# A change to a kernel

A Trainium2 kernel in Tile for eight cores. Each change is traced through the code before it is run; then its result is given, and at the end why.

## The inputs

From the reference program:

~~~python
kernel_name = 'mk_prb_d2_jaxref_r8_2739e7'
~~~

The reference program's inputs, by name, type and shape, before any split over the cores:

~~~text
L0_attn_hidden_states: bfloat16 [4, 512, 256]
L0_attn_w_qkv: bfloat16 [768, 256]
L0_attn_b_qkv: bfloat16 [768]
L0_attn_w_out: bfloat16 [256, 256]
L0_attn_b_out: bfloat16 [256]
L0_ffn_gate_weight: bfloat16 [16, 256]
L0_ffn_w_gate: bfloat16 [16, 256, 176]
L0_ffn_w_up: bfloat16 [16, 256, 176]
L0_ffn_w_down: bfloat16 [16, 176, 256]
L0_ffn_ws_gate: bfloat16 [256, 352]
L0_ffn_ws_up: bfloat16 [256, 352]
L0_ffn_ws_down: bfloat16 [352, 256]
L1_attn_w_qkv: bfloat16 [384, 256]
L1_attn_b_qkv: bfloat16 [384]
L1_attn_w_out: bfloat16 [256, 256]
L1_attn_b_out: bfloat16 [256]
L1_ffn_W1: bfloat16 [7, 256, 256]
L1_ffn_Wg: bfloat16 [7, 256, 256]
L1_ffn_W2: bfloat16 [7, 256, 256]
L1_ffn_Ws1: bfloat16 [256, 256]
L1_ffn_Wsg: bfloat16 [256, 256]
L1_ffn_Ws2: bfloat16 [256, 256]
L1_ffn_gate_w: bfloat16 [256, 7]
L1_ffn_gate_b: bfloat16 [7]
L1_ffn_biases: bfloat16 [7]
~~~

## The kernel

This version passes the check below. Parts that the changes do not touch are left out, as marked.

~~~python
from contextlib import ExitStack
import concourse.bass as bass
from concourse import mybir
from concourse.libnrt import (
    PhysicalAddress,
    get_dma_mask_from_physical,
    logical_to_physical_core_id,
)
# ... lines 9 to 14 stand in the diff
AX = mybir.AxisListType
# ... lines 16 to 22 stand in the diff
    phys = logical_to_physical_core_id(arm.logical - arm.logical % 8 + rank)
    pa = PhysicalAddress.from_phys(phys)
    return pa, get_dma_mask_from_physical(arm.pa.phys, phys)
def kernel(tc, ins, outs):
    with ExitStack() as es:
        _build(tc, ins, outs, es)
def _build(tc, ins, outs, es):
    nc = tc.nc
    cst = es.enter_context(tc.sbuf_pool(name="cst", bufs=1))
    wk = es.enter_context(tc.sbuf_pool(name="wk", bufs=2))
    ps = es.enter_context(tc.psum_pool(name="ps", bufs=1))
    es.enter_context(tc.manual_schedule(engines={ET.PE, ET.DVE, ET.Activation}))
    def st(shape, dt, name):
        return cst.tile(shape, dt, name=name, tag=name)
    def psum_t(shape, dt=F32):
        return ps.tile(shape, dt, name="pt", tag="t", bufs=1)
    def psum_m(shape, dt=F32):
        return ps.tile(shape, dt, name="pm", tag="m", bufs=1)
    def psum_b(shape, dt=F32):
        return ps.tile(shape, dt, name="pb", tag="accb", bufs=1)
    def psum_s(shape, dt=F32):
        return ps.tile(shape, dt, name="pss", tag="s", bufs=2)
    mm = nc.tensor.matmul
    peer = st([128, 2, 2, 128], F16, "peer")
    gat = st([128, 7, 2, 256], BF16, "gat")
    cc = es.enter_context(tc.collective(replica_groups=GROUPS, shared_outs=[peer[:], gat[:]], sems=3))
    recv0, recv1, rv = cc.sems
    dr = es.enter_context(tc.tile_pool(name="dr", bufs=1, space=bass.MemoryType.DRAM))
    V, S, G, T = nc.vector, nc.scalar, nc.gpsimd, nc.tensor
# ... lines 52 to 54 left out
    for i, off in ((0, half * 256), (1, 256 - half * 256)):
        nc.sync.dma_start(
            out=xa[:, 2 * i : 2 * i + 2, :],
            in_=x_in[0, bass.ds(off, 256), :].rearrange("(t p) h -> p t h", p=128),
        )
    wq0 = st([128, 6, 256], BF16, "wq0")
    S.dma_start(out=wq0[:], in_=ins["L0_attn_w_qkv"].rearrange("(c p) h -> p c h", p=128))
    b0row = st([128, 128], BF16, "b0row")
    V.memset(b0row[:], 0.0)
    S.dma_start(out=b0row[0:6, :], in_=ins["L0_attn_b_qkv"].rearrange("(c p) -> c p", p=128))
# ... lines 65 to 67 left out
    nc.sync.dma_start(out=wsg[:], in_=ins["L0_ffn_ws_gate"].rearrange("(k p) f -> p k f", p=128))
    nc.sync.dma_start(out=wsu[:], in_=ins["L0_ffn_ws_up"].rearrange("(k p) f -> p k f", p=128))
    gw0 = st([16, 256], BF16, "gw0")
    nc.sync.dma_start(out=gw0[:], in_=ins["L0_ffn_gate_weight"][:, :])
    wo0 = st([128, 2, 256], BF16, "wo0")
# ... lines 73 to 80 stand in the diff
    cb = (0, 4, 11, 16, 22)
    for i in range(4):
        e0, e1 = eb[i : i + 2]
        for dst, name in ((wg, "L0_ffn_w_gate"), (wu, "L0_ffn_w_up")):
            for k in range(2):
                nc.sync.dma_start(
                    out=dst[:, k, e0:e1, :],
# ... lines 88 to 99 left out
    w1o = st([128, 2, 256], BF16, "w1o")
    nc.sync.dma_start(out=w1o[:], in_=ins["L1_attn_w_out"].rearrange("(c p) h -> p c h", p=128))
# ... lines 102 to 122 left out
    for dst, name in ((W1, "L1_ffn_Ws1"), (Wg, "L1_ffn_Wsg"), (W2, "L1_ffn_Ws2")):
        nc.sync.dma_start(out=dst[:, 7, :, :], in_=ins[name].rearrange("(k p) f -> p k f", p=128))
    for dst, name in ((W1, "L1_ffn_W1"), (Wg, "L1_ffn_Wg"), (W2, "L1_ffn_W2")):
        nc.sync.dma_start(out=dst[:, 0:7, :, :], in_=ins[name].rearrange("e (k p) f -> p e k f", p=128))
    nc.sync.dma_start(out=bo1[:], in_=ins["L1_attn_b_out"][:].partition_broadcast(128))
    id32 = st([128, 128], F32, "id32")
    id16 = st([128, 128], F16, "id16")
    idb = st([128, 128], BF16, "idb")
    idm = st([128, 128], BF16, "idm")
    for t, v in ((id16, 1.0), (idb, 1.0), (id32, 1.0), (idm, 1.0 / 64)):
        G.memset(t[:], 0.0)
# ... lines 134 to 141 stand in the diff
    Wz1 = st([128, 2, 128], BF16, "Wz1")
    V.memset(Wz1[:], 0.0)
    sel = st([128, 2816], F16, "sel")
    for lo, hi in ((0, 768), (768, 1792), (1792, 2816)):
        v = sel[:, lo:hi]
        G.memset(v, 1.0)
        G.affine_select(
            out=v, in_=v, compare_op=ALU.is_ge, fill=0.0, base=lo, pattern=[[1, hi - lo]], channel_multiplier=-176
        )
        G.affine_select(
            out=v, in_=v, compare_op=ALU.is_ge, fill=0.0, base=175 - lo, pattern=[[-1, hi - lo]],
# ... lines 153 to 157 left out
    bd = st([128, 4, 32], BF16, "bd")
    bdsel = st([128, 4, 32], BF16, "bdsel")
    G.memset(bdsel[:], 0.0)
    for r in range(4):
        G.memset(bdsel[32 * r : 32 * r + 1, r, :], 1.0)
    offc = st([128, 1], F32, "offc")
    mpad = [st([128, 4, 128], BF16, f"mpad{i}") for i in range(2)]
    for t in mpad:
        G.memset(t[:], 0.0)
    wqp = st([128, 2, 8, 128], BF16, "wqp")
# ... lines 168 to 179 stand in the diff
    xn32 = st([128, 2, 256], F32, "xn32")
    xnT = st([128, 2, 512], F16, "xnT")
    xnT32 = st([128, 2, 256], F32, "xnT32")
    A = st([128, 2, 256], F16, "A")
    woT = st([128, 2, 256], BF16, "woT")
    M0 = st([128, 2, 256], F16, "M0")
# ... lines 186 to 189 left out
    tmpT = st([128, 2, 256], F16, "tmpT")
    xr = st([128, 2, 256], F32, "xr")
    stt = [st([128, 2, 6], F32, f"stt{i}") for i in range(2)]
    mv = [st([128, 2, 2], F32, f"mv{i}") for i in range(2)]
    rs = [st([128, 2], F32, f"rs{i}") for i in range(2)]
    nmr = st([128, 2], F32, "nmr")
    pa = psum_m([128, 2, 256])
    for h1 in range(2):
        for o in range(2):
            mm(pa[:, h1, :], wq0[:, o, 128 * h1 : 128 * h1 + 128], wq0[:, 2 + o, :], start=o == 0, stop=o == 1)
    pb0 = psum_b([128, 6])
    mm(pb0[:], b0row[:], idb[:, 0:6], start=True, stop=True)
    bn(xa, 0, stt[0], 0)
# ... lines 203 to 213 stand in the diff
    V.tensor_copy(b0c[:], pb0[:])
    for t in range(2):
        S.activation(xn32[:, t, :], xa[:, t, :], ACTF.Identity, bias=nmr[:, t : t + 1], scale=rs[0][:, t : t + 1])
# ... lines 217 to 223 stand in the diff
        for t in range(2):
            for k in range(2):
                T.transpose(pt[:, k, t, :], xn[:, 2 * hv + t, 128 * k : 128 * k + 128], id16[:])
        V.tensor_copy(xnT[:, :, 256 * hv : 256 * hv + 256], pt[:].rearrange("p k t c -> p k (t c)"))
    def transpose2(dst, src, psum, cp):
        pt = psum([128, 2, 2, 128], BF16)
        for oc in range(2):
            for k in range(2):
                T.transpose(pt[:, k, oc, :], src[:, oc, 128 * k : 128 * k + 128], idb[:])
        cp(dst[:], pt[:].rearrange("p k o c -> p k (o c)"))
    x_transposes(0)
    pkb = psum_b([128, 2])
    for h2 in range(2):
        for o in range(2):
            mm(pkb[:, h2 : h2 + 1], wq0[:, 2 + o, 128 * h2 : 128 * h2 + 128], b0c[:, o : o + 1], start=o == 0, stop=o == 1)
    V.tensor_scalar(kb[:], pkb[:], 1.0 / 16, None, ALU.mult)
    ptm = psum_m([128, 2, 256])
# ... lines 241 to 247 stand in the diff
        V.tensor_scalar(tmpT[:, h2, :], ptm[:, h2, :], 1.0 / 16, kb[:, h2 : h2 + 1], ALU.mult, ALU.add)
    x_transposes(1)
    def gate_w():
        pt = psum_t([128, 2, 128])
        for qt in range(2):
            mm(pt[:, qt, :], Wz[:, qt, :], id16[:], start=True, stop=True)
        V.tensor_copy(WT0[:], pt[:].rearrange("p q c -> p (q c)"))
    def m0_mm():
        pm_ = psum_t([128, 2, 256])
        for h1 in range(2):
            for o in range(2):
                mm(pm_[:, h1, :], wq0[:, 4 + o, 128 * h1 : 128 * h1 + 128], woT[:, o, :], start=o == 0, stop=o == 1)
        S.copy(M0[:], pm_[:])
    def rb_mm():
        pb = psum_t([128, 256])
        for o in range(2):
            mm(pb[:], b0c[:, 4 + o : 5 + o].to_broadcast([128, 128]), woT[:, o, :], start=o == 0, stop=o == 1)
        V.tensor_tensor(rb0[:], pb[:], bo0[:], ALU.add)
        for t in range(2):
            G.tensor_tensor(xr[:, t, :], xa[:, t, :], rb0[:], ALU.add)
    PT0 = st([128, 4, 256], F16, "PT0")
    ctxT0 = st([128, 2, 256], F16, "ctxT0")
    def pt_trans(qt):
        pt = psum_t([128, 4, 128], F16)
        for kt in range(4):
            T.transpose(pt[:, kt, :], P0[:, qt, 128 * kt : 128 * kt + 128], id16[:])
        S.copy(PT0[:, :, 128 * qt : 128 * qt + 128], pt[:])
    def ctx_mm():
        pt = psum_t([128, 2, 256])
        for h in range(2):
            for kt in range(4):
                mm(pt[:, h, :], xn[:, kt, 128 * h : 128 * h + 128], PT0[:, kt, :], start=kt == 0, stop=kt == 3)
        S.copy(ctxT0[:], pt[:])
    def up_mm(s, wgate, wup, cols, rhs, tok):
        for which, w in ((0, wgate), (1, wup)):
# ... lines 283 to 290 stand in the diff
    def acc_of(qt):
        if acc0[qt] is None:
            acc0[qt] = ps.tile([128, 256], F32, name=f"acc0{qt}", tag=("acc", "accb")[qt], bufs=1)
        return acc0[qt]
    def att_out():
        for qt in range(2):
            for h in range(2):
                mm(acc_of(qt)[:], ctxT0[:, h, 128 * qt : 128 * qt + 128], M0[:, h, :],
                   start=not st0[qt], stop=False, skip_group_check=True)
                st0[qt] = True
    def up0(i):
        s = psum_s([128, 2, 2, 256])
# ... lines 303 to 305 left out
        else:
            c = 256 * (i - 2)
            cols = [(c, 128), (c + 128, 128)]
            wa, wb_ = (lambda k, c, n: wgf[:, k, c : c + n]), (lambda k, c, n: wuf[:, k, c : c + n])
        up_mm(s, wa, wb_, cols, lambda k: xnT[:, k, 0:256], slice(0, 256))
        n, nn = cols[0][1], len(cols)
        if i < 2:
            sl = wk.tile([128, 2, 256], F32, name="sl2", tag="e1th", bufs=2)
            S.activation(sl[0:n, 0:nn, :], s[0:n, 0, 0:nn, :], ACTF.Tanh, scale=0.5)
        else:
            sl = wk.tile([128, 2, 256], F16, name="sl", tag="e0sl", bufs=3)
            S.activation(sl[0:n, 0:nn, :], s[0:n, 0, 0:nn, :], ACTF.Silu)
        pairs[i] = (s, sl, n, nn)
    def t0(i):
        s, sl, n, nn = pairs[i]
        t = wk.tile([128, 2, 256], F16, name="tt", tag="e0tt", bufs=5)
        if i < 2:
            w = wk.tile([128, 2, 256], F32, name="w2", tag="e1w", bufs=2)
            V.scalar_tensor_tensor(
                w[0:n, 0:nn, :], sl[0:n, 0:nn, :], 1.0, s[0:n, 0, 0:nn, :], ALU.add, ALU.mult
            )
            sl = w
        V.tensor_tensor(t[0:n, 0:nn, :], s[0:n, 1, 0:nn, :], sl[0:n, 0:nn, :], ALU.mult)
        pairs[i] = t
    def wb0(i):
        wb = psum_m([128, 2, 256])
        for ci in range(2):
            c = 256 * (i - 2) + 128 * ci
            mm(wb[:, ci, :], sel[:, c : c + 128], WT0[:], start=True, stop=True)
        a = wk.tile([128, 2, 256], F16, name="aa", tag="e0aa", bufs=11)
        V.tensor_tensor(a[:], wb[:], pairs[i][:], ALU.mult)
        pairs[i] = a
    def down0(i, qt, last=False):
        if i == 0:
            ch = [(wsd[:, 0, :], 128), (wsd[:, 1, :], 128)]
        elif i == 1:
# ... lines 342 to 344 left out
        for ci, (w, n) in enumerate(ch):
            mm(acc_of(qt)[:], pairs[i][0:n, ci, 128 * qt : 128 * qt + 128], w,
               start=not st0[qt], stop=last and ci == len(ch) - 1, skip_group_check=True)
            st0[qt] = True
# ... lines 349 to 355 stand in the diff
        for k in range(2):
            for oc in range(3):
                T.transpose(pt[:, k, oc, :], w1q[:, oc, 128 * k : 128 * k + 128], idb[:])
        for k in range(2):
            for a in range(2):
                S.copy(
# ... lines 362 to 364 left out
            S.copy(
                wkp[:, k, :, :].rearrange("p a (r e) -> p a r e", r=4)[:, :, :, 0:8],
                pt[:, k, 2, 0:64].rearrange("p (a r d) -> p a r d", a=2, r=4),
            )
        S.copy(wv1[:], pt[:, :, 2, 64:128])
    def prep_b():
        pt = psum_t([128, 10])
        mm(pt[:], brow[:].rearrange("p r e -> p (r e)"), idb[:, 0:10], start=True, stop=True)
        V.tensor_copy(bq1[:], pt[:, 0:8])
        V.scalar_tensor_tensor(bk1[:], col8[:].to_broadcast([128, 2]), 64.0, pt[:, 8:10], ALU.mult, ALU.add)
        V.tensor_copy(gw1f[:], gw1[:])
        V.tensor_scalar(offc[:], col8[:], -OFF * 8.0 ** 0.5 / 64, None, ALU.mult)
        G.tensor_scalar(W2[:, 7, :, :], W2[:, 7, :, :], 0.5, None, ALU.mult)
    def prep_bd():
        pt = psum_t([128, 128])
        mm(pt[:], ones8[:], bdsel[:].rearrange("p r e -> p (r e)"), start=True, stop=True)
        V.tensor_copy(bd[:].rearrange("p r e -> p (r e)"), pt[:])
# ... lines 382 to 384 left out
    pg = psum_t([128, 2, 16], BF16)
    for k in range(2):
        T.transpose(pg[:, k, :], gw0[:, 128 * k : 128 * k + 128], idb[0:16, 0:16])
    V.tensor_copy(gT0[:], pg[:])
    p32 = psum_m([128, 2, 2, 128], F32)
    for t in range(2):
        for k in range(2):
            T.transpose(p32[:, k, t, :], xn32[:, t, 128 * k : 128 * k + 128], id32[:])
    S.copy(xnT32[:], p32[:].rearrange("p k t c -> p k (t c)"))
    P0 = st([128, 2, 512], F16, "P0")
    nm0 = st([128, 2], F32, "nm0")
    sm0 = st([128, 2], F32, "sm0")
    psc = [psum_b([128, 512]), psum_t([128, 512])]
    for qt in range(2):
# ... lines 399 to 401 left out
    for qt in range(2):
        V.tensor_reduce(nm0[:, qt : qt + 1], psc[qt][:], AX.X, ALU.max, negate=True)
        S.activation(P0[:, qt, :], psc[qt][:], ACTF.Exp, bias=nm0[:, qt : qt + 1], accum_out=sm0[:, qt : qt + 1])
    plg = psum_m([128, 2, 16])
    for qt in range(2):
        for k in range(2):
            mm(plg[:, qt, :], xnT32[:, k, 128 * qt : 128 * qt + 128], gT0[:, k, :], start=k == 0, stop=k == 1)
# ... lines 409 to 414 left out
    WT0 = st([128, 256], F16, "WT0")
    V.tensor_copy(lg0[:], plg[:])
    for qt in range(2):
        V.max(mx0[:, qt, :], lg0[:, qt, :])
    V.tensor_scalar(ng0[:], mx0[:, :, 0], -1.0, None, ALU.mult)
    for qt in range(2):
        S.activation(ex0[:, qt, :], lg0[:, qt, :], ACTF.Exp, bias=ng0[:, qt : qt + 1], accum_out=sg0[:, qt : qt + 1])
    S.preload_act_table(ACTF.Silu)
    V.reciprocal(sm0[:], sm0[:])
    for qt in range(2):
        V.tensor_scalar(P0[:, qt, :], P0[:, qt, :], sm0[:, qt : qt + 1], None, ALU.mult)
    V.reciprocal(sg0[:], sg0[:])
    for qt in range(2):
        V.scalar_tensor_tensor(Wt0[:, qt, :], lg0[:, qt, :], mx0[:, qt, 3:4], ex0[:, qt, :], ALU.is_ge, ALU.mult)
        V.tensor_scalar(Wz[:, qt, 0:16], Wt0[:, qt, :], sg0[:, qt : qt + 1], None, ALU.mult)
    NP = 13
    HOLD = 6
    def prep_sd():
        G.tensor_scalar(wsd[:, 0:2, :], wsd[:, 0:2, :], 0.5, None, ALU.mult)
        G.tensor_scalar(wsd[0:96, 2, :], wsd[0:96, 2, :], 0.5, None, ALU.mult)
    prep_sd()
    extra = {
        2: [lambda: transpose2(woT, wo0, psum_b, S.copy)],
        3: [gate_w],
        4: [lambda: pt_trans(0)],
        5: [lambda: pt_trans(1)],
        6: [m0_mm],
        7: [ctx_mm],
# ... lines 443 to 449 stand in the diff
        for f in extra.get(i, []):
            f()
        if i - 1 >= 3:
            wb0(i - 1)
# ... lines 454 to 472 left out
    down0(NP - 1, 0, last=True)
    x1 = st([128, 2, 256], F32, "x1")
    y32 = st([128, 2, 256], F32, "y32")
    yT32 = st([128, 2, 2, 128], F32, "yT32")
    yT = st([128, 2, 2, 128], F16, "yT")
# ... lines 478 to 499 stand in the diff
            cc.remote_dma(dst, yT[:, t, :, :], remote_sem=sem, pid=pa_.pnc, routing_id=pa_.rid, dma_engine_mask=mask)
    def q_proj(t, a, psum, eng):
        pq = psum([128, 4, 128])
        for j in range(4):
            for k in range(2):
                mm(pq[:, j, :], wqp[:, k, 4 * a + j, :], yT[:, t, k, :], start=k == 0, stop=k == 1)
        dst = qT[:, a, :, 128 * t : 128 * t + 128]
        if eng is V:
            V.tensor_tensor(dst, pq[:], bq1[:, 4 * a : 4 * a + 4].unsqueeze(2).to_broadcast([128, 4, 128]), ALU.add)
# ... lines 509 to 556 stand in the diff
    s1 = st([128, 2], F32, "s1")
    pr1 = st([128, 2, 7], F32, "pr1")
    bp1 = st([128, 2, 8], F32, "bp1")
    mx1 = st([128, 2, 8], F32, "mx1")
    w1s = st([128, 2], F32, "w1s")
    Wt1 = st([128, 2, 7], F32, "Wt1")
    G.memset(bp1[:], -1.0e30)
    def gate1_a(psum):
        plg = psum([128, 2, 8])
        for qt in range(2):
            for k in range(2):
                mm(plg[:, qt, 0:7], yT32[:, qt, k, :], gw1f[:, k, :], start=k == 0, stop=k == 1)
        V.tensor_tensor(lg1[:], plg[:, :, 0:7], gb1[:].unsqueeze(1).to_broadcast([128, 2, 7]), ALU.add)
        V.tensor_reduce(ng1[:], lg1[:], AX.X, ALU.max, negate=True)
        for qt in range(2):
            S.activation(ex1[:, qt, :], lg1[:, qt, :], ACTF.Exp, bias=ng1[:, qt : qt + 1], accum_out=s1[:, qt : qt + 1])
    def gate1_b():
        V.reciprocal(s1[:], s1[:])
        for qt in range(2):
            V.tensor_scalar(pr1[:, qt, :], ex1[:, qt, :], s1[:, qt : qt + 1], None, ALU.mult)
        V.tensor_tensor(bp1[:, :, 0:7], pr1[:], bs1[:].unsqueeze(1).to_broadcast([128, 2, 7]), ALU.add)
        for qt in range(2):
            V.max(mx1[:, qt, :], bp1[:, qt, :])
            V.scalar_tensor_tensor(
                Wt1[:, qt, :], bp1[:, qt, 0:7], mx1[:, qt, 2:3], pr1[:, qt, :], ALU.is_ge, ALU.mult,
                accum_out=w1s[:, qt : qt + 1],
            )
        V.reciprocal(w1s[:], w1s[:])
        for qt in range(2):
# ... lines 586 to 592 stand in the diff
            tt1[e] = wk.tile([128, 2, 256], BF16, name="tt1", tag="e0aa", bufs=11)
        return tt1[e]
    ups = {}
    WT1 = st([8, 256], BF16, "WT1")
    WB1 = st([128, 7, 256], BF16, "WB1")
    def up1_mm(e, toks):
        if e not in ups:
            ups[e] = psum_s([128, 2, 2, 256])
        for t in toks:
            up_mm(
                ups[e], lambda k, c, n: W1[:, e, k, c : c + n], lambda k, c, n: Wg[:, e, k, c : c + n],
                [(0, 128), (128, 128)], (lambda k: yT[:, :, k, :]) if t is None else (lambda k: yT[:, t, k, :]),
                slice(0, 256) if t is None else slice(128 * t, 128 * t + 128),
            )
    def act1(e):
        s = ups[e]
        th = wk.tile([128, 2, 256], F32, name="th", tag="e1th", bufs=2)
        w = wk.tile([128, 2, 256], F32, name="w", tag="e1w", bufs=2)
# ... lines 611 to 626 stand in the diff
            mm(pt[:, qt, :], Wz1[:, qt, :], idb[:], start=True, stop=True)
        V.tensor_copy(WT1[:], pt[0:8, :, :].rearrange("p q c -> p (q c)"))
        wdr = dr.tile([8, 256], BF16, name="wdr")
        nc.sync.dma_start(out=wdr[:], in_=WT1[:])
        nc.sync.dma_start(
            out=WB1[:].rearrange("p e t -> p (e t)"),
            in_=wdr[0:7, :].rearrange("e t -> (e t)").partition_broadcast(128),
        )
    a1s = {}
    def mul1(e):
        if e < 7:
            G.tensor_tensor(tt1[e][:], tt1[e][:], WB1[:, e, :].unsqueeze(1).to_broadcast([128, 2, 256]), ALU.mult)
        a1s[e] = tt1[e][:]
    def down1(e, last=False):
        if accs[0] is None:
            accs[0] = ps.tile([128, 2, 256], F32, name="acc1", tag="acc", bufs=1)
        for ci in range(2):
            for qt in range(2):
                mm(accs[0][:, qt, :], a1s[e][:, ci, 128 * qt : 128 * qt + 128], W2[:, e, ci, :],
# ... lines 646 to 795 stand in the diff
        if r == 0:
            cc.wait_entry_barrier(synchronizes=[gat[:]])
            nc.sync.dma_start(out=ov[:, 0, :, :], in_=xo[:])
            n = 0
            for o in range(1, 8):
                src = logical_to_physical_core_id(arm.logical + o)
                n += bin(get_dma_mask_from_physical(src, arm.pa.phys)).count("1")
            cc.wait_inc(rv, n, acquire=[gat[:]])
            nc.sync.dma_start(out=ov[:, 1:8, :, :], in_=gat[:])
        else:
            pa_, mask = _route(arm, 0)
            cc.remote_dma(gat[:, r - 1, :, :], xo[:], remote_sem=rv, pid=pa_.pnc, routing_id=pa_.rid, dma_engine_mask=mask)
~~~

## The check

Each version is built for the chip and then run in the instruction-level simulator with its race detector on. The run must end, and the outputs must be finite and agree with the reference within bounds. A version can fail by a data race, a semaphore race, a deadlock, NaN or inf, wrong values, a read of memory that it has not written, or a refusal by the build. The simulator fills memory that was never written with NaN and refuses most reads of bytes that still belong to an earlier tile. Tile gives a tile its slot at its first write; tiles of one tag take their slots in the order in which the code first writes them, while other ready work may be reordered; a deadlock over slots is found when the kernel is built. The race detector takes semaphore waits and drains, with what follows from them, as order. Queue order serves between TensorE's matmuls and transposes, except in the row-tile case below; on another engine it does not order a compute instruction's write after an earlier compute instruction's read, whatever the distance. It also counts as data races, when nothing orders them, two engines on one PSUM bank and 32-partition quadrant, reads included; two matmuls from different row tiles of one tiling mode into one bank and quadrant; and two Pool instructions in which different Q7 cores both read or both write the same 16 partitions, the cores being counted from each operand's start partition. A wait on an engine's compute instruction covers its earlier compute instructions. Most reads of SBUF or PSUM bytes last written under another tensor's name are refused, padding included.

## Change 1, to the kernel above

~~~diff
--- before.py
+++ after.py
@@ -9,6 +9,7 @@
 F32 = mybir.dt.float32
 BF16 = mybir.dt.bfloat16
 U8 = mybir.dt.uint8
+I32 = mybir.dt.int32
 F16 = mybir.dt.float16
 ALU = mybir.AluOpType
 ACTF = mybir.ActivationFunctionType
@@ -16,7 +17,8 @@
 ET = mybir.EngineType
 GROUPS = [list(range(8))]
 EPS = 1e-5
-OFF = 64.0
+OFF = 72.0
+DEN_MAX = 1.0e34
 def input_shard_spec():
     return {"L0_attn_hidden_states": (("core_a", "core_b"), None, None)}
 def _route(arm, rank):
@@ -73,8 +75,10 @@
     nc.sync.dma_start(out=wo0[:], in_=ins["L0_attn_w_out"].rearrange("(c p) h -> p c h", p=128))
     bo0 = st([128, 256], BF16, "bo0")
     nc.sync.dma_start(out=bo0[:], in_=ins["L0_attn_b_out"][:].partition_broadcast(128))
-    wg = st([128, 2, 16, 176], BF16, "wg")
-    wu = st([128, 2, 16, 176], BF16, "wu")
+    wg, wu = (
+        wk.tile([128, 8192], BF16, name=n, tag="PT", bufs=2)[:, 0:5632].rearrange("p (k e f) -> p k e f", k=2, e=16)
+        for n in ("wg", "wu")
+    )
     wd = st([128, 22, 256], BF16, "wd")
     wd_v = ins["L0_ffn_w_down"].rearrange("e f h -> (e f) h").rearrange("(c p) h -> p c h", p=128)
     eb = (0, 3, 8, 12, 16)
@@ -134,8 +138,9 @@
         G.affine_select(
             out=t[:], in_=t[:], compare_op=ALU.not_equal, fill=v, base=0, pattern=[[-1, 128]], channel_multiplier=1
         )
-    epst = st([128, 1], F32, "epst")
-    V.memset(epst[:], EPS)
+    nhalf = st([128, 2], F32, "nhalf")
+    V.memset(nhalf[:], -0.5)
+    ve = [st([128, 2], F32, f"ve{i}") for i in range(2)]
     col8 = st([128, 1], F32, "col8")
     Wz = st([128, 2, 128], F16, "Wz")
     V.memset(Wz[:], 0.0)
@@ -168,12 +173,17 @@
     G.memset(wqp[:], 0.0)
     wkp = st([128, 2, 2, 128], BF16, "wkp")
     G.memset(wkp[:], 0.0)
-    vp = st([128, 4, 8, 9], BF16, "vp")
-    G.memset(vp[:], 1.0)
+    vp = st([128, 4, 8, 32], BF16, "vp")
+    G.memset(vp[:], 0.0)
+    ones32 = st([128, 32], BF16, "ones32")
+    V.memset(ones32[:], 1.0)
+    w1oP = st([128, 2, 2, 4, 128], BF16, "w1oP")
+    G.memset(w1oP[:], 0.0)
     def bn(src, t, stt, i):
         V.bn_stats(stt[:, i, :], src[:, t, :])
-    def rstd(rs, mv):
-        S.activation(rs[:], mv[:, :, 1], ACTF.Sqrt, bias=epst[:])
+    def rstd(i, c=slice(0, 2)):
+        V.tensor_scalar(ve[i][:, c], mv[i][:, c, 1], EPS, None, ALU.add)
+        G.tensor_tensor(rs[i][:, c], ve[i][:, c], nhalf[:, c], ALU.pow)
     def norm_to(dst, src, mv, rs, t, i):
         V.tensor_scalar(dst[:, t, :], src[:, t, :], mv[:, i, 0:1], rs[:, i : i + 1], ALU.subtract, ALU.mult)
     xn = st([128, 4, 256], F16, "xn")
@@ -203,11 +213,10 @@
     bn(xa, 1, stt[0], 1)
     V.bn_aggr(mv[0][:, 0, :], stt[0][:, 0, :])
     V.bn_aggr(mv[0][:, 1, :], stt[0][:, 1, :])
-    rstd(rs[0], mv[0])
+    rstd(0)
     V.tensor_reduce(col8[:], id32[:, 8::32], AX.X, ALU.add)
     bn(xa, 2, stt[1], 0)
     S.copy(A[:], pa[:])
-    V.reciprocal(rs[0][:], rs[0][:])
     norm_to(xn, xa, mv[0], rs[0], 0, 0)
     norm_to(xn, xa, mv[0], rs[0], 1, 1)
     V.scalar_tensor_tensor(nmr[:], mv[0][:, :, 0], -1.0, rs[0][:], ALU.mult, ALU.mult)
@@ -217,7 +226,7 @@
     bn(xa, 3, stt[1], 1)
     V.bn_aggr(mv[1][:, 0, :], stt[1][:, 0, :])
     V.bn_aggr(mv[1][:, 1, :], stt[1][:, 1, :])
-    rstd(rs[1], mv[1])
+    rstd(1)
     S.preload_act_table(ACTF.Exp)
     def x_transposes(hv):
         pt = psum_t([128, 2, 2, 128], F16)
@@ -241,7 +250,6 @@
     for h2 in range(2):
         for h1 in range(2):
             mm(ptm[:, h2, :], A[:, h1, 128 * h2 : 128 * h2 + 128], xnT[:, h1, 0:256], start=h1 == 0, stop=h1 == 1)
-    V.reciprocal(rs[1][:], rs[1][:])
     norm_to(xn, xa, mv[1], rs[1], 2, 0)
     norm_to(xn, xa, mv[1], rs[1], 3, 1)
     for h2 in range(2):
@@ -283,8 +291,8 @@
             for ci, (c, n) in enumerate(cols):
                 for k in range(2):
                     mm(s[0:n, which, ci, tok], w(k, c, n), rhs(k), start=k == 0, stop=k == 1)
-    wgf = wg[:].rearrange("p k e f -> p k (e f)")
-    wuf = wu[:].rearrange("p k e f -> p k (e f)")
+    wgf = wg.rearrange("p k e f -> p k (e f)")
+    wuf = wu.rearrange("p k e f -> p k (e f)")
     acc0 = [None, None]
     st0 = [False, False]
     pairs = {}
@@ -349,7 +357,20 @@
     wv1 = st([128, 2, 64], BF16, "wv1")
     bq1 = st([128, 8], F32, "bq1")
     bk1 = st([128, 2], F32, "bk1")
-    w1oT = st([128, 2, 256], BF16, "w1oT")
+    woP = st([128, 2, 4, 256], BF16, "woP")
+    def prep_wo():
+        for a in range(2):
+            for oc in range(2):
+                G.tensor_copy(
+                    w1oP[:, oc, a, :, :].rearrange("p j (r e) -> p j r e", r=4)[:, :, :, 0:8],
+                    w1o[:, oc, 128 * a : 128 * a + 128].rearrange("p (r j d) -> p j r d", r=4, j=4),
+                )
+    def prep_wo_t(a):
+        pt = psum_t([128, 4, 2, 128], BF16)
+        for j in range(4):
+            for oc in range(2):
+                T.transpose(pt[:, j, oc, :], w1oP[:, oc, a, j, :], idb[:])
+        S.copy(woP[:, a, :, :], pt[:].rearrange("p j o c -> p j (o c)"))
     gw1f = st([128, 2, 7], F32, "gw1f")
     def prep_q():
         pt = psum_t([128, 2, 3, 128], BF16)
@@ -443,7 +464,8 @@
         8: [rb_mm, att_out],
         9: [prep_q],
         10: [prep_b],
-        11: [prep_bd, lambda: transpose2(w1oT, w1o, psum_t, S.copy)],
+        11: [prep_bd, prep_wo, lambda: prep_wo_t(0)],
+        12: [lambda: prep_wo_t(1)],
     }
     for i in range(2, NP):
         up0(i)
@@ -478,22 +500,25 @@
     qT = st([128, 2, 4, 256], F16, "qT")
     kT = st([128, 2, 512], F16, "kT")
     SC = 8.0 ** -0.5
-    def x1_add(t):
+    post = {}
+    turn = [0]
+    def nb(shape, dt=F32):
+        turn[0] ^= 1
+        return (psum_m, psum_b)[turn[0]](shape, dt)
+    def x1_stats(t):
         V.tensor_tensor(x1[:, t, :], acc0[t][:], xr[:, t, :], ALU.add)
-    def x1_stats(t):
         bn(x1, t, stt[0], t)
         V.bn_aggr(mv[0][:, t, :], stt[0][:, t, :])
-        S.activation(rs[1][:, t : t + 1], mv[0][:, t, 1:2], ACTF.Sqrt, bias=epst[:])
+        rstd(0, slice(t, t + 1))
     def y_norm(t):
-        V.reciprocal(rs[1][:, t : t + 1], rs[1][:, t : t + 1])
-        V.tensor_scalar(y32[:, t, :], x1[:, t, :], mv[0][:, t, 0:1], rs[1][:, t : t + 1], ALU.subtract, ALU.mult)
+        V.tensor_scalar(y32[:, t, :], x1[:, t, :], mv[0][:, t, 0:1], rs[0][:, t : t + 1], ALU.subtract, ALU.mult)
         G.tensor_tensor(x1[:, t, :], x1[:, t, :], bo1[:], ALU.add)
-    def y_trans(t):
+    def y_trans(t, cp):
         pt = psum_m([128, 2, 128], F32)
         for k in range(2):
             T.transpose(pt[:, k, :], y32[:, t, 128 * k : 128 * k + 128], id32[:])
-        V.tensor_copy(yT[:, t, :, :], pt[:])
-        return pt
+        cp(yT[:, t, :, :], pt[:])
+        S.copy(yT32[:, t, :, :], pt[:])
     def send(t, dst, sem):
         for arm in tc.SwitchCoreId([ET.Pool], n=128):
             pa_, mask = _route(arm, (arm.logical % 8) ^ 1)
@@ -509,48 +534,46 @@
         else:
             for j in range(4):
                 S.activation(dst[:, j, :], pq[:, j, :], ACTF.Identity, bias=bq1[:, 4 * a + j : 4 * a + j + 1])
-    def k_mm(src, psum):
-        p = psum([128, 2, 2, 128])
+    sq = st([128, 2, 512], BF16, "sq")
+    nw = st([128, 2, 128], F32, "nw")
+    mk = st([128, 2, 128], U8, "mk")
+    ks = st([128, 2, 128], F16, "ks")
+    bdm = bd[:].rearrange("p r e -> p (r e)")
+    def blk(b):
+        return slice(128 * b, 128 * b + 128)
+    def k_mm(src, t, b, psum, eng):
+        p = psum([128, 2, 128])
         for a in range(2):
             for k in range(2):
-                mm(p[:, a, :, :], wkp[:, k, a, :], src[:, :, k, :], start=k == 0, stop=k == 1)
-        return p
-    def v_mm(src, psum):
+                mm(p[:, a, :], wkp[:, k, a, :], src[:, t, k, :], start=k == 0, stop=k == 1)
+        for a in range(2):
+            S.activation(sq[:, a, blk(b)], p[:, a, :], ACTF.Square, bias=bk1[:, a : a + 1])
+        if eng is V:
+            V.tensor_tensor(kT[:, :, blk(b)], p[:], bk1[:].unsqueeze(2).to_broadcast([128, 2, 128]), ALU.add)
+        else:
+            for a in range(2):
+                S.activation(kT[:, a, blk(b)], p[:, a, :], ACTF.Identity, bias=bk1[:, a : a + 1])
+    def challenge(b, psum):
+        pn = psum([128, 2, 128])
+        for a in range(2):
+            mm(pn[:, a, :], bdm, sq[:, a, blk(b)], start=True, stop=True)
+        if b == 0:
+            S.copy(nw[:], pn[:])
+            S.copy(ks[:], kT[:, :, blk(0)])
+            return
+        V.tensor_tensor(mk[:], pn[:], nw[:], ALU.is_ge)
+        V.copy_predicated(ks[:], mk[:], kT[:, :, blk(b)])
+        if b < 3:
+            V.tensor_tensor(nw[:], pn[:], nw[:], ALU.max)
+    def v_proj(src, hv, psum):
         p = psum([128, 2, 64])
         for t in range(2):
             for k in range(2):
                 mm(p[:, t, :], src[:, t, k, :], wv1[:, k, :], start=k == 0, stop=k == 1)
-        return p
-    def k_ev(p, hv):
-        v = kT[:, :, 256 * hv : 256 * hv + 256]
-        for a in range(2):
-            S.activation(
-                sq[:, a, 256 * hv : 256 * hv + 256], p[:, a, :, :].rearrange("p t c -> p (t c)"), ACTF.Square,
-                bias=bk1[:, a : a + 1],
-            )
-        V.tensor_tensor(
-            v, p[:].rearrange("p a t c -> p a (t c)"), bk1[:].unsqueeze(2).to_broadcast([128, 2, 256]), ALU.add
-        )
-    def v_ev(p, hv):
         V.tensor_tensor(
             vp[:, 2 * hv : 2 * hv + 2, :, 0:8], p[:].rearrange("p t (g d) -> p t g d", g=8),
             bv1[:].rearrange("p (g d) -> p g d", g=8).unsqueeze(1).to_broadcast([128, 2, 8, 8]), ALU.add,
         )
-    sq = st([128, 2, 512], BF16, "sq")
-    nw = st([128, 2, 2, 128], F32, "nw")
-    mk = st([128, 2, 128], U8, "mk")
-    ks = st([128, 2, 128], F16, "ks")
-    bdm = bd[:].rearrange("p r e -> p (r e)")
-    def challenge(pn, b, blk, last):
-        V.tensor_tensor(mk[:], pn[:, :, 128 * b : 128 * b + 128], nw[:, :, 0, :], ALU.is_ge)
-        V.copy_predicated(ks[:], mk[:], kT[:, :, 128 * blk : 128 * blk + 128])
-        if not last:
-            V.tensor_tensor(nw[:, :, 0, :], pn[:, :, 128 * b : 128 * b + 128], nw[:, :, 0, :], ALU.max)
-    def norms(hv, psum):
-        pn = psum([128, 2, 256])
-        for a in range(2):
-            mm(pn[:, a, :], bdm, sq[:, a, 256 * hv : 256 * hv + 256], start=True, stop=True)
-        return pn
     lg1 = st([128, 2, 7], F32, "lg1")
     ex1 = st([128, 2, 7], F32, "ex1")
     ng1 = st([128, 2], F32, "ng1")
@@ -586,7 +609,6 @@
             V.tensor_scalar(Wz1[:, qt, 0:7], Wt1[:, qt, :], w1s[:, qt : qt + 1], 0.5, ALU.mult, ALU.mult)
     started = [False]
     accs = [None]
-    ctx1 = st([128, 2, 256], F16, "ctx1")
     tt1 = {}
     def tt_of(e):
         if e not in tt1:
@@ -611,16 +633,20 @@
         S.activation(th[:], s[:, 0, :, :], ACTF.Tanh, scale=0.5)
         V.scalar_tensor_tensor(w[:], th[:], 1.0, s[:, 0, :, :], ALU.add, ALU.mult)
         V.tensor_tensor(tt_of(e)[:], s[:, 1, :, :], w[:], ALU.mult)
-    def half1(e, ci):
-        s = psum_m([128, 2, 256])
+    def half1(n, e, ci):
+        s = nb([128, 2, 256])
         for which, wt in ((0, W1), (1, Wg)):
             for k in range(2):
                 mm(s[:, which, :], wt[:, e, k, 128 * ci : 128 * ci + 128], yT[:, :, k, :], start=k == 0, stop=k == 1)
-        th = wk.tile([128, 256], F32, name="thh", tag="e1thh", bufs=2)
-        w = wk.tile([128, 256], F32, name="wh", tag="e1wh", bufs=2)
-        S.activation(th[:], s[:, 0, :], ACTF.Tanh, scale=0.5)
-        V.scalar_tensor_tensor(w[:], th[:], 1.0, s[:, 0, :], ALU.add, ALU.mult)
-        V.tensor_tensor(tt_of(e)[:, ci, :], s[:, 1, :], w[:], ALU.mult)
+        def rest():
+            th = wk.tile([128, 256], F32, name="thh", tag="e1thh", bufs=2)
+            w = wk.tile([128, 256], F32, name="wh", tag="e1wh", bufs=2)
+            S.activation(th[:], s[:, 0, :], ACTF.Tanh, scale=0.5)
+            V.scalar_tensor_tensor(w[:], th[:], 1.0, s[:, 0, :], ALU.add, ALU.mult)
+            V.tensor_tensor(tt_of(e)[:, ci, :], s[:, 1, :], w[:], ALU.mult)
+            if ci == 1:
+                mul1(e)
+        post.setdefault(n + 1, []).append(rest)
     def wb1(psum):
         pt = psum([128, 2, 128])
         for qt in range(2):
@@ -646,150 +672,212 @@
                    start=not started[0], stop=last and ci == 1 and qt == 1, skip_group_check=True)
                 started[0] = True
     units = [(0, 0), (0, 1), (1, 0), (1, 1)]
-    def max_part(u, r, psum):
+    PTs = {}
+    sps = {}
+    avs = {}
+    ctxP = st([128, 2, 2, 4, 128], F16, "ctxP")
+    rmin = st([128, 256], BF16, "rmin")
+    rm = st([128, 4], F32, "rm")
+    xo = st([128, 2, 256], BF16, "xo")
+    V.memset(rm[:], 1.0)
+    G.memset(rmin[:], -1.0)
+    def max_part(u, r):
         qt, a = units[u]
-        p = psum([128, 4, 128])
+        p = nb([128, 4, 128])
         for j in range(4):
             mm(p[:, j, :], qT[32 * r : 32 * r + 9, a, j, 128 * qt : 128 * qt + 128],
                ks[32 * r : 32 * r + 9, a, :], start=True, stop=True)
         V.tensor_reduce(mpad[u % 2][:, :, 32 * r + 8], p[:], AX.X, ALU.max, negate=True)
-    def max_add(u, psum, halves=(None,)):
+    def shift_add(u, pr, off):
         qt, a = units[u]
-        pt = psum([128, 4, 128])
+        pt = nb([128, 4, 128])
         for j in range(4):
             mm(pt[:, j, :], mpad[u % 2][:, j, :], idm[:], start=True, stop=True)
-        for h in halves:
-            pr = slice(0, 128) if h is None else slice(64 * h, 64 * h + 64)
-            qv = qT[pr, a, :, 128 * qt : 128 * qt + 128]
+        qv = qT[pr, a, :, 128 * qt : 128 * qt + 128]
+        if off:
             V.scalar_tensor_tensor(qv, pt[pr], offc[pr, 0:1], qv, ALU.add, ALU.add)
-    PTs = {}
-    def st_mm(s, kt):
-        u, rp = divmod(s, 2)
+        else:
+            V.tensor_tensor(qv, pt[pr], qv, ALU.add)
+    def st_mm(n):
+        u, rp, kt = n // 8, n // 4 % 2, n % 4
         qt, a = units[u]
-        if kt == 0:
-            PTs[s] = wk.tile([128, 4, 2, 4, 128], BF16, name="PT", tag="PT", bufs=2)
+        if n % 8 == 0:
+            PTs[u] = wk.tile([128, 8192], BF16, name="PT", tag="PT", bufs=2)[:].rearrange(
+                "p (kt rp ri j q) -> p kt rp ri j q", kt=4, rp=2, ri=2, j=4
+            )
         p = psum_s([128, 2, 512])
         for ri in range(2):
             r = 2 * rp + ri
-            mm(p[:, ri, :], kT[32 * r : 32 * r + 9, a, 128 * kt : 128 * kt + 128],
+            mm(p[:, ri, :], kT[32 * r : 32 * r + 9, a, blk(kt)],
                qT[32 * r : 32 * r + 9, a, :, 128 * qt : 128 * qt + 128], start=True, stop=True)
-        S.activation(PTs[s][:, kt, :, :, :], p[:].rearrange("p r (j q) -> p r j q", j=4), ACTF.Exp, scale=SC)
-    rcs = st([128, 8, 2, 4], F32, "rcs")
-    def av_mm(s):
-        u, rp = divmod(s, 2)
+        sps[n] = p
+    def exp(n):
+        u, rp, kt = n // 8, n // 4 % 2, n % 4
+        S.activation(PTs[u][:, kt, rp], sps[n][:].rearrange("p r (j q) -> p r j q", j=4), ACTF.Exp, scale=SC)
+    def av(u, jp, kt, rs_, psum):
         qt, a = units[u]
-        pt = psum_t([128, 2, 4, 9])
-        for ri in range(2):
-            for j in range(4):
-                for kt in range(4):
-                    mm(pt[:, ri, j, :], PTs[s][:, kt, ri, j, :], vp[:, kt, 4 * a + 2 * rp + ri, :],
-                       start=kt == 0, stop=kt == 3)
-        rc = rcs[:, s, :, :]
-        V.reciprocal(rc, pt[:, :, :, 8])
-        g0 = 4 * a + 2 * rp
-        dst = ctx1[:, qt, 32 * g0 : 32 * g0 + 64].rearrange("p (r j d) -> p r j d", r=2, j=4)
-        V.tensor_tensor(dst, pt[:, :, :, 0:8], rc.unsqueeze(3).to_broadcast([128, 2, 4, 8]), ALU.mult)
-    xo = st([128, 2, 256], BF16, "xo")
-    ctxT = st([128, 2, 2, 128], F16, "ctxT")
+        if (u, jp) not in avs:
+            avs[u, jp] = psum([128, 2, 256])
+        p = avs[u, jp]
+        for w in range(2):
+            for r in rs_:
+                mm(p[32 * r : 32 * r + 32, w, :], ones32[:] if w else vp[:, kt, 4 * a + r, :],
+                   PTs[u][:, kt, r // 2, r % 2, 2 * jp : 2 * jp + 2, :],
+                   start=w == 0 and kt == 0, stop=w == 1 and kt == 3, skip_group_check=True)
+    def av_fin(u, jp, low=None):
+        qt, a = units[u]
+        p = avs.pop((u, jp))
+        rec = wk.tile([128, 256], F32, name="rec", tag="rec", bufs=2)
+        V.reciprocal(rec[:], p[:, 1, :])
+        V.tensor_tensor(
+            ctxP[:, qt, a, 2 * jp : 2 * jp + 2, :], p[:, 0, :].rearrange("p (j q) -> p j q", j=2),
+            rec[:].rearrange("p (j q) -> p j q", j=2), ALU.mult,
+        )
+        if low == "pool":
+            lowt = wk.tile([128, 256], BF16, name="lowt", tag="lowt", bufs=2)
+            G.tensor_scalar(lowt[:], rec[:], 1.0 / DEN_MAX, None, ALU.is_lt)
+            G.tensor_tensor(rmin[:], rmin[:], lowt[:], ALU.add)
+        elif low is not None:
+            V.tensor_reduce(rm[:, low : low + 1], rec[:], AX.X, ALU.min)
     def moe_add():
         for qt in range(2):
             V.tensor_tensor(x1[:, qt, :], accs[0][:, qt, :], x1[:, qt, :], ALU.add)
-    def out_proj(qt):
-        pt = psum_t([128, 2, 128], F16)
-        for k in range(2):
-            T.transpose(pt[:, k, :], ctx1[:, qt, 128 * k : 128 * k + 128], id16[:])
-        V.tensor_copy(ctxT[:, qt, :, :], pt[:])
-        po = psum_b([128, 256])
-        for k in range(2):
-            mm(po[:], ctxT[:, qt, k, :], w1oT[:, k, :], start=k == 0, stop=k == 1)
-        V.tensor_tensor(xo[:, qt, :], po[:], x1[:, qt, :], ALU.add)
-    x1_add(0)
+    po = {}
+    def out_mm(qt, a):
+        if qt not in po:
+            po[qt] = psum_m([128, 256])
+        for j in range(4):
+            mm(po[qt][:], ctxP[:, qt, a, j, :], woP[:, a, j, :], start=a == 0 and j == 0, stop=a == 1 and j == 3,
+               skip_group_check=True)
+    def out_add(qt):
+        V.tensor_tensor(xo[:, qt, :], po.pop(qt)[:], x1[:, qt, :], ALU.add)
     x1_stats(0)
     for i in range(HOLD + 2, NP):
         down0(i, 1, last=i == NP - 1)
     y_norm(0)
-    x1_add(1)
+    S.preload_act_table(ACTF.Exp)
+    y_trans(0, S.copy)
+    send(0, peer[:, 0, :, :], recv0)
     x1_stats(1)
-    S.preload_act_table(ACTF.Exp)
-    py = y_trans(0)
-    S.copy(yT32[:, 0, :, :], py[:])
-    send(0, peer[:, 0, :, :], recv0)
+    k_mm(yT, 0, 0, psum_b, S)
     q_proj(0, 0, psum_t, S)
-    up1_mm(7, [0])
     y_norm(1)
-    py = y_trans(1)
-    S.copy(yT32[:, 1, :, :], py[:])
+    y_trans(1, V.tensor_copy)
     send(1, peer[:, 1, :, :], recv1)
     cc.wait_inc(recv0, 16, acquire=[peer[:, 0, :, :]])
     cc.wait_inc(recv1, 16, acquire=[peer[:, 1, :, :]])
-    pk = k_mm(yT, psum_b)
-    k_ev(pk, 0)
-    up1_mm(7, [1])
-    pv = v_mm(yT, psum_m)
-    v_ev(pv, 0)
+    challenge(0, psum_b)
+    k_mm(yT, 1, 1, psum_t, V)
+    up1_mm(7, [None])
+    challenge(1, psum_b)
+    v_proj(yT, 0, psum_m)
     act1(7)
-    pn = norms(0, psum_t)
-    S.copy(nw[:], pn[:].rearrange("p a (b c) -> p a b c", b=2))
-    S.copy(ks[:], kT[:, :, 0:128])
-    V.tensor_tensor(mk[:], nw[:, :, 1, :], nw[:, :, 0, :], ALU.is_ge)
-    V.copy_predicated(ks[:], mk[:], kT[:, :, 128:256])
-    V.tensor_tensor(nw[:, :, 0, :], nw[:, :, 0, :], nw[:, :, 1, :], ALU.max)
     up1_mm(0, [None])
+    q_proj(0, 1, psum_t, S)
+    k_mm(peer, 0, 2, psum_b, V)
     act1(0)
-    q_proj(0, 1, psum_m, S)
-    pk = k_mm(peer, psum_b)
-    k_ev(pk, 1)
-    pv = v_mm(peer, psum_t)
-    v_ev(pv, 1)
-    pn = norms(1, psum_m)
-    challenge(pn, 0, 2, False)
-    challenge(pn, 1, 3, True)
-    q_proj(1, 0, psum_t, S)
-    for r in range(2):
-        max_part(0, r, (psum_b, psum_m)[r])
-    max_add(0, psum_t, [0])
-    for r in range(2, 4):
-        max_part(0, r, (psum_b, psum_m)[r % 2])
-    gate1_a(psum_b)
-    q_proj(1, 1, psum_m, S)
+    challenge(2, psum_m)
+    k_mm(peer, 1, 3, psum_t, V)
+    challenge(3, psum_m)
+    v_proj(peer, 1, psum_b)
+    max_part(0, 0)
+    max_part(0, 1)
+    shift_add(0, slice(0, 64), True)
     mul1(7)
+    allp = slice(0, 128)
     fill = {
-        (0, 0): [lambda: max_add(0, psum_t, [1]), lambda: max_part(1, 0, psum_b)],
-        (0, 1): [lambda: max_part(1, 1, psum_b), lambda: half1(1, 0)],
-        (0, 2): [lambda: max_part(1, 2, psum_b), lambda: down1(7)],
-        (0, 3): [lambda: max_part(1, 3, psum_b), lambda: half1(1, 1)],
-        (1, 1): [lambda: max_add(1, psum_b), gate1_b],
-        (1, 2): [lambda: half1(2, 0)],
-        (1, 3): [lambda: wb1(psum_b), lambda: half1(2, 1)],
-        (2, 0): [lambda: max_part(2, 0, psum_b), lambda: mul1(0), lambda: mul1(1), lambda: mul1(2)],
-        (2, 1): [lambda: half1(3, 0)],
-        (2, 2): [lambda: max_part(2, 1, psum_b)],
-        (2, 3): [lambda: half1(3, 1), lambda: max_part(2, 2, psum_b)],
-        (3, 0): [lambda: max_part(2, 3, psum_b), lambda: mul1(3)],
-        (3, 1): [lambda: half1(4, 0), lambda: down1(0)],
-        (3, 2): [lambda: max_add(2, psum_b)],
-        (3, 3): [lambda: half1(4, 1), lambda: down1(1)],
-        (4, 0): [lambda: max_part(3, 0, psum_b), lambda: mul1(4)],
-        (4, 1): [lambda: half1(5, 0), lambda: down1(2)],
-        (4, 2): [lambda: max_part(3, 1, psum_b)],
-        (4, 3): [lambda: half1(5, 1), lambda: max_part(3, 2, psum_b), lambda: down1(3)],
-        (5, 0): [lambda: max_part(3, 3, psum_b), lambda: mul1(5)],
-        (5, 1): [lambda: half1(6, 0)],
-        (5, 2): [lambda: max_add(3, psum_b), lambda: down1(4)],
-        (5, 3): [lambda: half1(6, 1), lambda: mul1(6)],
-        (6, 1): [lambda: down1(5)],
-        (6, 3): [lambda: down1(6, last=True), moe_add],
-        (7, 1): [lambda: out_proj(0)],
+        0: [lambda n: max_part(0, 2), lambda n: max_part(0, 3)],
+        1: [lambda n: shift_add(0, slice(64, 128), True), lambda n: gate1_a(nb)],
+        2: [lambda n: max_part(1, 0), lambda n: gate1_b()],
+        3: [lambda n: max_part(1, 1), lambda n: wb1(nb), lambda n: mul1(0)],
+        4: [lambda n: max_part(1, 2), lambda n: down1(7)],
+        5: [lambda n: max_part(1, 3), lambda n: q_proj(1, 0, nb, V)],
+        6: [lambda n: shift_add(1, allp, True)],
+        7: [lambda n: q_proj(1, 1, nb, V), lambda n: half1(n, 1, 0)],
+        8: [lambda n: half1(n, 1, 1)],
+        9: [lambda n: max_part(2, 0)],
+        10: [lambda n: half1(n, 2, 0)],
+        11: [lambda n: max_part(2, 1)],
+        12: [lambda n: half1(n, 2, 1), lambda n: max_part(2, 2)],
+        13: [lambda n: max_part(2, 3), lambda n: down1(0)],
+        14: [lambda n: shift_add(2, allp, True), lambda n: half1(n, 3, 0)],
+        15: [lambda n: half1(n, 3, 1)],
+        16: [lambda n: down1(1)],
+        17: [lambda n: max_part(3, 0), lambda n: half1(n, 4, 0)],
+        18: [lambda n: max_part(3, 1)],
+        19: [lambda n: half1(n, 4, 1), lambda n: down1(2)],
+        20: [lambda n: max_part(3, 2)],
+        21: [lambda n: half1(n, 5, 0), lambda n: max_part(3, 3)],
+        22: [lambda n: shift_add(3, allp, True), lambda n: down1(3)],
+        23: [lambda n: half1(n, 5, 1)],
+        24: [lambda n: half1(n, 6, 0)],
+        25: [lambda n: half1(n, 6, 1)],
+        26: [lambda n: down1(4)],
+        27: [lambda n: out_mm(0, 0), lambda n: out_mm(0, 1)],
+        28: [lambda n: down1(5)],
+        30: [lambda n: down1(6, last=True), lambda n: moe_add(), lambda n: out_add(0), lambda n: out_mm(1, 0)],
     }
-    for s in range(8):
-        for kt in range(4):
-            st_mm(s, kt)
-            if kt == 1 and s >= 1:
-                av_mm(s - 1)
-            for f in fill.get((s, kt), []):
-                f()
-    av_mm(7)
-    out_proj(1)
+    st_mm(0)
+    for n in range(32):
+        exp(n)
+        if n < 31:
+            st_mm(n + 1)
+        for f in post.get(n, []):
+            f()
+        for f in fill.get(n, []):
+            f(n)
+        pieces = []
+        if 8 <= n < 24:
+            pieces = [(n // 8 - 1, n % 8 // 4, n % 4)]
+        elif 24 <= n < 28:
+            pieces = [(2, (n - 24) // 2, 2 * (n % 2) + i) for i in range(2)]
+        for u, jp, kt in pieces:
+            av(u, jp, kt, range(4), psum_t)
+            if kt == 3:
+                av_fin(u, jp, "pool")
+        for rp, kts in {28: [(0, (0, 1))], 29: [(0, (2, 3))], 30: [(1, (0, 1))], 31: [(1, (2, 3))]}.get(n, []):
+            for kt in kts:
+                for jp in range(2):
+                    av(3, jp, kt, (2 * rp, 2 * rp + 1), (psum_t, psum_b)[jp])
+        if n == 30:
+            V.tensor_reduce(rm[:, 2:3], rmin[:], AX.X, ALU.max, negate=True)
+    av_fin(3, 0, 0)
+    av_fin(3, 1, 1)
+    out_mm(1, 1)
+    f01 = st([128, 4], BF16, "f01")
+    fi = st([1, 1], I32, "fi")
+    V.tensor_scalar(f01[:], rm[:], 1.0 / DEN_MAX, None, ALU.is_lt)
+    pf = psum_t([1, 4])
+    mm(pf[:], ones32[:, 0:1], f01[:], start=True, stop=True)
+    with nc.allow_low_precision("counts of at most 512"):
+        V.tensor_reduce(fi[:], pf[:], AX.X, ALU.add)
+    out_add(1)
+    bad = nc.values_load(
+        fi[:], engines=(ET.PE, ET.DVE, ET.Activation, ET.Pool, ET.SP), min_val=0, max_val=512
+    )
+    with tc.If(bad > 0, preferred_fallthrough_block=False):
+        for u in range(4):
+            qt, a = units[u]
+            for r in range(4):
+                for jp in range(2):
+                    p = psum_s([128, 2, 512])
+                    for ji in range(2):
+                        j = 2 * jp + ji
+                        mm(p[:, ji, :], qT[32 * r : 32 * r + 9, a, j, 128 * qt : 128 * qt + 128],
+                           kT[32 * r : 32 * r + 9, a, :], start=True, stop=True)
+                    V.tensor_reduce(mpad[u % 2][:, 2 * jp : 2 * jp + 2, 32 * r + 8], p[:], AX.X, ALU.max, negate=True)
+            shift_add(u, allp, False)
+            for n in range(8 * u, 8 * u + 8):
+                st_mm(n)
+                exp(n)
+            for jp in range(2):
+                for kt in range(4):
+                    av(u, jp, kt, range(4), psum_t)
+                av_fin(u, jp)
+            if u % 2:
+                out_mm(qt, 0)
+                out_mm(qt, 1)
+                out_add(qt)
     ov = outs[0].rearrange("b s h -> (b s) h").rearrange("(r t p) h -> p r t h", t=2, p=128)
     for arm in tc.SwitchCoreId([ET.Pool, ET.SP], n=128):
         r = arm.logical % 8
~~~

### Trace

Step 1. Hunks in order.
- I32 is added, OFF goes 64→72, DEN_MAX=1e34 is new.
- wg/wu become views of 8192-element tiles of wk tag "PT".
- epst is replaced by nhalf and ve.
- vp grows to [128,4,8,32] and is zeroed; ones32 and w1oP are new.
- rstd becomes an add on V plus a pow on G; four reciprocals go.
- wgf/wuf lose `[:]`.
- w1oT becomes woP, with prep_wo and prep_wo_t at extra 11 and 12.
- nb alternates tags m/accb; x1_stats, y_norm and y_trans are rewritten.
- - k_mm and challenge work per 128-key block.
- half1 defers its tail through `post`.
- max_part, shift_add, st_mm, exp, av, av_fin, out_mm, the fill table and the `If` fallback are new or rewritten. ctx1, ctxT and rcs go.

Step 2. Slots of tag PT. wg and wu are written first by the weight DMAs. 5632 elements equal 2·16·176. PTs[0] is first written by exp(0), after `for i in range(2, NP): up0(i)` has read both. Would PTs[2] block? Its first write is exp(16), and PTs[0] is last read by `av(u, jp, kt, range(4), psum_t)` at n=15, before exp(16) in code order. PTs[3] starts at exp(24); PTs[1] is last read at n=23. No cycle. 4·2·2·4·128=8192, so exp fills every element of a PT tile.

Step 3. Space: wg, wu and PT together go from 38912 to 32768 bytes a partition. vp, w1oP, woP, ctxP, rec, lowt and rmin add more than that saves, but the total cannot be formed from the printed lines.

Step 4. rstd: V writes ve, G writes rs with both operands [128,2] in SBUF, nhalf set by memset. (var+eps)^-0.5 replaces Sqrt plus reciprocal. The removed reciprocals match: rs[0], rs[1], and rs[1] in y_norm, which now reads rs[0][:, t] as written by `rstd(0, slice(t, t + 1))`. The Trainium skill does not say whether Pool takes pow in a tensor_tensor; no printed line shows a refusal.

Step 5. PSUM tags m and accb under nb. Could a deferred half1 tile be asked for again before its reader? n=12: half1(2,1) takes one tag, max_part(2,2) the other, and post at 13 reads the first before max_part(2,3) runs. n=21: half1(5,0), then max_part(3,3) on the other tag; post at 22 comes before shift_add(3). n=24 and 25: post drains first. From n=27 po[0] holds m; nb is not called again until the `If`. po[0] is popped at n=30 before out_mm(1,0) takes m. av(3,1) takes accb at n=28, when no half1 is pending. No slot cycle shows.

Step 6. Row tiles. st_mm puts ri=0 and ri=1 into separate 2 KiB halves of an s tile. max_part uses one r per tile, and the fallback one r and jp per tile. Two row tiles never share a bank while unread.

Step 7. av accumulation. For each r the output is quadrant r of one bank, with `start=w == 0 and kt == 0`. As the Trainium skill's PSUM page has it, such a matmul clears the bits of the whole bank on that quadrant, so the first w=1 matmul overwrites and kt=1..3 add. Unit 3, r=2,3 starts at n=30 in its own quadrants, leaving r=0,1 alone. exp(28) and exp(29) precede the kt 0,1 reads at n=30, and exp(30), exp(31) precede those at n=31. At the end p[:,0] holds the numerator in rows 32r..32r+7 and zero in rows 8..31 of each quadrant, and p[:,1] holds the sum in all 32 rows. The division is finite.

Step 8. Order of the shift. r=0,1 are shifted before st_mm(0); rows 64..127 are shifted at n=1, before st_mm(4) at n=3. shift_add(1) at n=6 precedes st_mm(8) at n=7; shift_add(2) at 14 precedes st_mm(16) at 15; shift_add(3) at 22 precedes st_mm(24) at 23. q_proj(1,0) at 5 precedes max_part(2,0) at 9. These hold.

Step 9. Experts. down1 runs 7,0,1,2,3,4,5,6 at n=4,13,16,19,22,26,28,30. mul1(6) comes in post at 26. moe_add at 30 precedes out_add(0). All eight are counted once.

Step 10. Does the new output projection pair each context row with its weight column? The removed code fixes the order: `dst = ctx1[:, qt, 32 * g0 : 32 * g0 + 64].rearrange("p (r j d) -> p r j d", r=2, j=4)` with g0=4a+2rp. Context column is 128a+32r+8j+d, and w1oT carried that order. In the new code ctxP[32r+d, qt, a, j, q] holds head (a,r,j), as av uses PT index r//2, r%2, j and v group 4a+r. So woP[32r+d, a, j, :] has to hold w1o column 128a+32r+8j+d.

Step 11. What prep_wo stores. Destination: `.rearrange("p j (r e) -> p j r e", r=4)[:, :, :, 0:8]`, axes p, j, r, e, shape [128,4,4,8]. Source: `.rearrange("p (r j d) -> p r j d", r=4, j=4)`, axes p, r, j, d, shape [128,4,4,8]. The copy goes by position. First trip, position (0,0): j=0,r=0 gets columns 0..7, correct. Position (0,1): destination j=0,r=1, source r=0,j=1, columns 8..15, where 32..39 are wanted. Position (2,3): destination j=2,r=3 gets columns 64+24=88..95, where 96+16=112..119 are wanted. Position (3,3): 120..127, correct. Only the four diagonal heads of each a are right; 24 of 32 heads meet another head's weights. Both sizes are 4, so no shape check objects.

Step 12. Could a later line swap it back? prep_wo_t transposes `w1oP[:, oc, a, j, :]` into pt[:, j, oc, :], and S.copy keeps j. out_mm pairs `ctxP[:, qt, a, j, :]` with `woP[:, a, j, :]`: same j, same partition. Lines 362 to 364, part of the q layout, are left out. The key copy and the removed ctx1 line still fix r as group and j as head within it, and the passing version used those same axes. Nothing undoes the swap.

Step 13. The flag. rm starts at 1.0; rmin starts at -1 and gains 1 per low reciprocal, so the negated maximum is 1 when none is low and at most 0 otherwise. f01, pf and fi are written before values_load. Even when taken, the fallback uses the same woP, so the swap remains.

Step 14. Weighing. No race, cycle or unwritten read was found. The pow on Pool and the space total stay open. The swapped r and j axes in prep_wo act on every run and core, leaving finite outputs with layer 1's attention projected through mismatched head weights. Only bounds loose enough to hide that term would let it through. The forecast is wrong values.

Verdict before the run: it gives wrong values (chance of passing: 7 in 100).

### Result

The version passed the check.

## Why change 1 passed

A near version was refused by the build:

~~~text
AssertionError: tensor_tensor on nc.gpsimd: min with in0 dt.float32, in1 dt.float32 and out dt.float32 has no Pool-engine datapath: with a floating-point out the Pool engine runs only pow, or add, subtract and mult on floating-point inputs (neuron-cc: NCC_IBIR766 "the Pool engine only supports pow/add/subtract/mult for float TensorTensor", or NCC_IXCG966 / NCC_IXCG083 when in0 is a 32- or 64-bit integer); use nc.vector.tensor_tensor
~~~

From that version to this one:

~~~diff
--- before.py
+++ after.py
@@ -677,9 +677,9 @@
     avs = {}
     ctxP = st([128, 2, 2, 4, 128], F16, "ctxP")
-    rmin = st([128, 256], F32, "rmin")
+    rmin = st([128, 256], BF16, "rmin")
     rm = st([128, 4], F32, "rm")
     xo = st([128, 2, 256], BF16, "xo")
     V.memset(rm[:], 1.0)
-    G.memset(rmin[:], 1.0)
+    G.memset(rmin[:], -1.0)
     def max_part(u, r):
         qt, a = units[u]
@@ -735,5 +735,7 @@
         )
         if low == "pool":
-            G.tensor_tensor(rmin[:], rmin[:], rec[:], ALU.min)
+            lowt = wk.tile([128, 256], BF16, name="lowt", tag="lowt", bufs=2)
+            G.tensor_scalar(lowt[:], rec[:], 1.0 / DEN_MAX, None, ALU.is_lt)
+            G.tensor_tensor(rmin[:], rmin[:], lowt[:], ALU.add)
         elif low is not None:
             V.tensor_reduce(rm[:, low : low + 1], rec[:], AX.X, ALU.min)
@@ -839,5 +841,5 @@
                     av(3, jp, kt, (2 * rp, 2 * rp + 1), (psum_t, psum_b)[jp])
         if n == 30:
-            V.tensor_reduce(rm[:, 2:3], rmin[:], AX.X, ALU.min)
+            V.tensor_reduce(rm[:, 2:3], rmin[:], AX.X, ALU.max, negate=True)
     av_fin(3, 0, 0)
     av_fin(3, 1, 1)
~~~

The easiest place to break was the overflow flag on Pool. `av_fin` with `low == "pool"` has to fold six reciprocal tiles, u=0..2 by jp=0..1, into `rmin`.

The near version did so with `G.tensor_tensor(rmin[:], rmin[:], rec[:], ALU.min)`, all float32, and the build refused exactly that. The deciding rule comes from the message: with a floating-point output, Pool's tensor_tensor runs only pow, add, subtract and mult.

Here `G.tensor_scalar(lowt[:], rec[:], 1.0 / DEN_MAX, None, ALU.is_lt)` makes a 0/1 tile, and the tensor_tensor that remains is `ALU.add`. `rmin` starts at -1 and ends between -1 and 5, exact in BF16. The negated maximum is 1 if no denominator was too large, and at most 0 otherwise. The test of `rm` against `1.0 / DEN_MAX` therefore still decides correctly. The same rule allows `ALU.pow` in `rstd`.

The new output projection also holds. `prep_wo` reads its source as `"p (r j d) -> p j r d"` and writes through `"p j (r e) -> p j r e"`, so `woP` at partition 32r+d, head j, holds column 128a+32r+8j+d, the order the removed `ctx1` line used. What the chip does with this version is not run.

The trace in hindsight. Step 11 went wrong. It gave the source of the copy in `prep_wo` as `"p (r j d) -> p r j d"`, the pattern of the removed `ctx1` line. The printed source is `"p (r j d) -> p j r d"`. Position (0,1) is then j=0, r=1 on both sides and takes columns 32..39, as wanted; position (2,3) takes 112..119. All 32 heads match, not 8. Copying the line's right-hand axes out again would have shown this before the run.

Step 12 built on the misquote: there was no swap to undo. Step 13's remark that a swap remains in the fallback, and the finding in step 14, fall with it. The passing version has no such fault.

Step 4 left `ALU.pow` open; the message now lists it as allowed. Step 13 followed the values of `rmin` but did not ask whether Pool may run the new operations, the point on which the near version failed.

To carry over. When a change repacks weights with rearrange on both sides of a copy, quote both patterns from the page again before indexing them. For every new floating-point tensor_tensor on Pool, check that its operation is pow, add, subtract or mult.
